# A change to a kernel

A Trainium2 kernel in Tile for eight cores. Each change is traced through the code before it is run; then its result is given, and at the end why.

## The inputs

From the reference program:

~~~python
kernel_name = 'mk_flamingo_gated_d1_seqx_r8_472787'
~~~

The reference program's inputs, by name, type and shape, before any split over the cores:

~~~text
x: bfloat16 [16, 128, 256]
fside_S2_0: bfloat16 [128]
ctx_2048: bfloat16 [16, 128, 256]
g_xattn: bfloat16 [1]
g_ffn: bfloat16 [1]
L0_xattn_k: bfloat16 [16, 256]
L0_ffn_Wr: bfloat16 [256, 8]
L0_ffn_We: bfloat16 [8, 256, 256]
L0_ffn_be: bfloat16 [8, 256]
~~~

## The kernel

This version passes the check below.

~~~python
import contextlib
from concourse import mybir
import concourse.bass as bass
from concourse.kernels.custom_comms.operand import DstId, remote_transfer
from concourse.libnrt import PhysicalAddress, get_dma_mask_from_physical, logical_to_physical_core_id
BF = mybir.dt.bfloat16
F32 = mybir.dt.float32
ALU = mybir.AluOpType
ACTF = mybir.ActivationFunctionType
ENG = mybir.EngineType
CORES = ("core_a", "core_b", "hbm")
P = 128
BIG = 3.0e38
def input_shard_spec():
    return {
        "x": (None, CORES, None),
        "ctx_2048": (None, CORES, None),
        "fside_S2_0": (CORES,),
        "L0_xattn_k": (CORES, None),
    }
def _phys(arm, rank):
    chip0 = arm.logical % 128 - arm.logical % 8
    return logical_to_physical_core_id(chip0 + rank, arm.node_id_4, trn_type="TRN2")
def _send_to_root(tc, cc, sem, land, res):
    for arm in tc.SwitchCoreId([ENG.Pool]):
        rank = arm.logical % 8
        root = _phys(arm, 0)
        mask = get_dma_mask_from_physical(arm.pa.phys, root)
        eng = [e for e in range(16) if mask >> e & 1]
        n = len(eng) // 8
        pnc = PhysicalAddress.from_phys(root).pnc
        cc.remote_dma_fused([
            remote_transfer(
                dst_ids=[DstId(rid=arm.pa.rid, pnc=pnc)],
                dma_engine_mask=sum(1 << e for e in eng[n * j:n * j + n]),
                remote_sem=sem.sem,
                src=res[16 * j:16 * j + 16, :],
                dst=land[16 * rank:16 * rank + 16, j, :],
            )
            for j in range(8)
        ])
        if rank == 0:
            total = 0
            for r in range(8):
                m = get_dma_mask_from_physical(_phys(arm, r), root)
                total += 8 * (m.bit_count() // 8)
            cc.wait_inc(sem, total, acquire=[land[:]])
def _store_root(tc, out, t, land):
    nc = tc.nc
    for arm in tc.SwitchCoreId([ENG.SP]):
        if arm.logical % 8 == 0:
            dst = out[:, :, :].rearrange("(t b) (r j) l -> t r b (j l)", t=2, j=8)[t]
            nc.sync.dma_start(out=dst, in_=land[:].rearrange("p j l -> p (j l)"))
def kernel(tc, ins, outs):
    nc = tc.nc
    x, ctx = ins["x"], ins["ctx_2048"]
    fs, kk = ins["fside_S2_0"], ins["L0_xattn_k"]
    gx, gf = ins["g_xattn"], ins["g_ffn"]
    Wr, We, be = ins["L0_ffn_Wr"], ins["L0_ffn_We"], ins["L0_ffn_be"]
    out = outs[0]
    R = range(2)
    PE, DVE, ACT, POOL = nc.tensor, nc.vector, nc.scalar, nc.gpsimd
    with contextlib.ExitStack() as es:
        sb = es.enter_context(tc.sbuf_pool(name="sb", bufs=1))
        ps = es.enter_context(tc.psum_pool(name="ps", bufs=1))
        def t_(name, shape, dt=BF):
            return sb.tile(shape, dt, name=name)
        def two(name, shape, dt=BF):
            return [t_(f"{name}{t}", shape, dt) for t in R]
        def misc(name, shape, dt=F32):
            return ps.tile(shape, dt, name=name, tag="misc", bufs=2)
        def bank(name, shape, dt=F32):
            return ps.tile(shape, dt, name=name, tag="y", bufs=4)
        es.enter_context(tc.manual_schedule(engines={ENG.PE, ENG.DVE, ENG.Activation, ENG.Pool, ENG.SP}))
        ident = t_("ident", [P, P])
        POOL.memset(ident[:], 0.0)
        POOL.affine_select(out=ident[:], in_=ident[:], compare_op=ALU.not_equal, fill=1.0, base=0, pattern=[[-1, P]], channel_multiplier=1)
        x_sb = t_("x_sb", [P, 2, 256])
        c_sb = t_("c_sb", [P, 2, 256])
        kpad = t_("kpad", [1, 2, 384])
        Tm = t_("Tm", [P, 640])
        g_sb = t_("g_sb", [P, 2])
        skip = t_("skip", [P, 1])
        wr_sb = t_("wr_sb", [P, 2, 8])
        be_sb = t_("be_sb", [8, 256])
        we_sb = [t_(f"we_sb{h}", [P, 2, 4, 256]) for h in R]
        DVE.memset(kpad[:, :, 0:128], 0.0)
        nc.sync.dma_start(out=x_sb[:], in_=x.rearrange("(t b) d l -> (b d) t l", t=2))
        ACT.dma_start(out=kpad[:, :, 128:384], in_=kk[:, :].unsqueeze(0))
        nc.sync.dma_start(out=c_sb[:], in_=ctx.rearrange("(t b) d l -> (b d) t l", t=2))
        ACT.preload_act_table(ACTF.Sigmoid)
        POOL.dma_start(out=g_sb[:, 0:1], in_=gx[:].unsqueeze(0).to_broadcast([P, 1]))
        POOL.dma_start(out=skip[:], in_=fs[:].unsqueeze(0).unsqueeze(2).to_broadcast([8, 16, 1]))
        POOL.dma_start(out=g_sb[:, 1:2], in_=gf[:].unsqueeze(0).to_broadcast([P, 1]))
        s = kpad[:, 0, 128:384]
        nc.sync.dma_start(out=Tm[:], in_=bass.AP(tensor=s.tensor, offset=s.offset, ap=[s.ap[0], [-1, P], [1, 640]]))
        nc.sync.dma_start(out=wr_sb[:], in_=Wr.rearrange("(c p) e -> p c e", p=P))
        for h in R:
            for c in R:
                nc.sync.dma_start(out=we_sb[h][:, c], in_=We[4 * h:4 * h + 4, 128 * c:128 * c + 128, :].rearrange("e p f -> p e f"))
        nc.sync.dma_start(out=be_sb[:], in_=be[:, :])
        land = two("land", [P, 8, 256])
        cc = es.enter_context(tc.collective(replica_groups=[list(range(8))], shared_outs=[l[:] for l in land], sems=2))
        warm = t_("warm", [P, 512])
        DVE.memset(warm[:], 0.0)
        eps = t_("eps", [P, 2], F32)
        mhalf = t_("mhalf", [P, 2], F32)
        DVE.memset(eps[:], 1e-5)
        DVE.memset(mhalf[:], -0.5)
        mx = two("mx", [P, 8], F32)
        for t in R:
            DVE.memset(mx[t][:], BIG)
        off = t_("off", [P, P])
        DVE.memset(off[:], -1.0 / 256)
        perm = t_("perm", [P, 8, 2, 8])
        DVE.tensor_copy(out=perm[:], in_=ident[:].rearrange("p (b h i) -> p i h b", h=2, i=8))
        permf = perm[:].rearrange("p i h b -> p (i h b)")
        cen = t_("cen", [P, P])
        DVE.tensor_scalar(out=cen[:], in0=ident[:], scalar1=-1.0 / 256, scalar2=None, op0=ALU.add)
        mr = t_("mr", [P, 16], F32)
        blk = t_("blk", [P, 16, 8])
        DVE.tensor_reduce(out=mr[:], in_=ident[:].rearrange("p (g i) -> p g i", i=8), axis=mybir.AxisListType.X, op=ALU.add)
        DVE.tensor_copy(out=blk[:], in_=mr[:].unsqueeze(2).to_broadcast([P, 16, 8]))
        junk = misc("junk", [P, 512])
        def filler(n, cols=512):
            for _ in range(n):
                PE.matmul(junk[:, 0:cols], lhsT=warm[:, 0:128], rhs=warm[:, 0:cols], start=True, stop=True)
        st = two("st", [P, 6], F32)
        mv1, ve1, rs1, rt1, sr1 = two("mv1", [P, 2], F32), *(two(n, [P, 1], F32) for n in ("ve1", "rs1", "rt1", "sr1"))
        xT, vT, cT, csT = (two(n, [P, 2, P]) for n in ("xT", "vT", "cT", "csT"))
        permr = two("permr", [P, P])
        xm, w, rc = (two(n, [P, 256]) for n in ("xm", "w", "rc"))
        kv = two("kv", [P, 2, 8, 8, 2, 8])
        prod = two("prod", [P, 2, 8, 8, 2, 8])
        tg = t_("tg", [P, 2], F32)
        tghn = t_("tghn", [P, 1], F32)
        bs = two("bs", [P, P])
        def stats1(t):
            DVE.bn_stats(out=st[t][:], in_=x_sb[:, t])
        def aggr1(t):
            DVE.bn_aggr(out=mv1[t][:], in_=st[t][:])
            DVE.tensor_scalar(out=ve1[t][:], in0=mv1[t][:, 1:2], scalar1=1e-5, scalar2=None, op0=ALU.add)
        def rstd1(t):
            POOL.tensor_tensor(out=rs1[t][:], in0=ve1[t][:], in1=mhalf[:, 0:1], op=ALU.pow)
            POOL.tensor_tensor(out=rt1[t][:], in0=rs1[t][:], in1=tg[:, 0:1], op=ALU.mult)
            POOL.tensor_tensor(out=permr[t][:], in0=permf, in1=rt1[t][:].to_broadcast([P, P]), op=ALU.mult)
        def perm_T(name, src, dst, copy, pool=bank, rhs=None):
            p = pool(name, [P, 2, P])
            for c in R:
                PE.matmul(p[:, c, :], lhsT=src[:, 128 * c:128 * c + 128], rhs=permf if rhs is None else rhs, start=True, stop=True)
            copy(out=dst[:], in_=p[:])
        def center(t, copy):
            p = bank(f"cenp{t}", [P, 2, P])
            for c in R:
                PE.matmul(p[:, c, :], lhsT=cen[:] if c == 0 else off[:], rhs=xT[t][:, 0, :], start=True, stop=False)
                PE.matmul(p[:, c, :], lhsT=off[:] if c == 0 else cen[:], rhs=xT[t][:, 1, :], start=False, stop=True)
            copy(out=vT[t][:], in_=p[:])
        def v4(a, c):
            return a[:, c].rearrange("p (i g) -> p i g", i=8)
        def v5(a, c):
            return a[:, c].rearrange("p (i h b) -> p i h b", i=8, h=2)
        def make_kv(eng, t, c):
            sh = [P, 8, 8, 16]
            eng.tensor_tensor(out=kv[t][:, c].rearrange("p i j h b -> p i j (h b)"), in0=v4(vT[t], c).unsqueeze(2).to_broadcast(sh),
                              in1=v4(cT[t], c).unsqueeze(1).to_broadcast(sh), op=ALU.mult)
        def conv(t, c, h):
            y = bank(f"y{t}{c}{h}", [P, 64, 8])
            def rhs(cc_):
                return kv[t][:, cc_, :, :, h, :].rearrange("p i j b -> p (i j) b")
            PE.matmul(y[:], lhsT=Tm[:, 384 * h:384 * h + 128], rhs=rhs(c), start=True, stop=(c == 0))
            if c == 1:
                PE.matmul(y[:], lhsT=Tm[:, 384 * h + 128:384 * h + 256], rhs=rhs(0), start=False, stop=True)
            return y
        def make_prod(t, c, h, y):
            DVE.tensor_tensor(out=prod[t][:, c, :, :, h, :], in0=y[:].rearrange("p (i j) b -> p i j b", i=8),
                              in1=v5(csT[t], c)[:, :, h, :].unsqueeze(2).to_broadcast([P, 8, 8, 8]), op=ALU.mult)
        def evac(t, c, h, y):
            ys = t_(f"ys{t}{c}{h}", [P, 64, 8])
            ACT.copy(out=ys[:], in_=y[:])
            return ys
        at = [ps.tile([P, 256], F32, name=f"at{t}") for t in R]
        def at_x(t):
            PE.matmul(at[t][:], lhsT=permf, rhs=x_sb[:, t], start=True, stop=False, skip_group_check=True)
        def at_skip(t):
            PE.matmul(at[t][:], lhsT=permf, rhs=rc[t][:], start=False, stop=False, skip_group_check=True)
        def at_sum(t, c):
            for i in range(8):
                PE.matmul(at[t][:, 128 * c:128 * c + 128], lhsT=prod[t][:, c, i].rearrange("p j h b -> p (j h b)"), rhs=ident[:],
                          start=False, stop=(c == 1 and i == 7), skip_group_check=True)
        def skip_v(t):
            POOL.tensor_tensor(out=xm[t][:], in0=x_sb[:, t], in1=mv1[t][:, 0:1].to_broadcast([P, 256]), op=ALU.subtract)
            POOL.tensor_tensor(out=w[t][:], in0=xm[t][:], in1=c_sb[:, t], op=ALU.mult)
            POOL.tensor_tensor(out=sr1[t][:], in0=skip[:], in1=rt1[t][:], op=ALU.mult)
            POOL.tensor_tensor(out=bs[t][:], in0=blk[:].rearrange("p g i -> p (g i)"), in1=sr1[t][:].to_broadcast([P, P]), op=ALU.mult)
        def skip_mm(t):
            sk = misc(f"sk{t}", [P, 256])
            PE.matmul(sk[:], lhsT=bs[t][:], rhs=w[t][:], start=True, stop=True)
            sks = t_(f"sks{t}", [P, 256])
            ACT.copy(out=sks[:], in_=sk[:])
            POOL.tensor_tensor(out=rc[t][:], in0=sks[:], in1=c_sb[:, t], op=ALU.mult)
        mv2, xc, xcT = two("mv2", [P, 2], F32), two("xc", [P, 256]), two("xcT", [P, 2, P])
        ve2, r0, r2 = (two(n, [P, 1], F32) for n in ("ve2", "r0", "r2"))
        wrn = t_("wrn", [P, 2, 8])
        fy, lgp = [[None] * 4 for _ in R], [None] * 2
        gate, gb = two("gate", [P, 8], F32), two("gb", [P, 8])
        def ffn_norm(t):
            DVE.bn_stats(out=st[t][:], in_=at[t][:])
            DVE.bn_aggr(out=mv2[t][:], in_=st[t][:])
            DVE.tensor_scalar(out=ve2[t][:], in0=mv2[t][:, 1:2], scalar1=1e-5, scalar2=0.25, op0=ALU.add, op1=ALU.mult)
            POOL.tensor_tensor(out=r0[t][:], in0=ve2[t][:], in1=mhalf[:, 0:1], op=ALU.pow)
            POOL.tensor_tensor(out=r2[t][:], in0=r0[t][:], in1=tghn[:], op=ALU.mult)
        def ffn_xc(t):
            ACT.activation(out=xc[t][:], in_=at[t][:], func=ACTF.Identity, bias=mv2[t][:, 0:1], scale=-1.0)
        def ffn_T(t):
            p = misc(f"xcTp{t}", [P, 2, P], BF)
            for c in R:
                PE.transpose(p[:, c, :], xc[t][:, 128 * c:128 * c + 128], ident[:])
            ACT.copy(out=xcT[t][:], in_=p[:])
        def ffn_lg(t):
            lgp[t] = misc(f"lg{t}", [P, 8])
            for c in R:
                PE.matmul(lgp[t][:], lhsT=xcT[t][:, c, :], rhs=wrn[:, c, :], start=(c == 0), stop=(c == 1))
        def ffn_mm(t, q):
            y = bank(f"f{t}{q}", [P, 2, 256])
            for c in R:
                PE.matmul(y[:].rearrange("p e f -> p (e f)"), lhsT=xcT[t][:, c, :],
                          rhs=we_sb[q // 2][:, c, 2 * (q % 2):2 * (q % 2) + 2].rearrange("p e f -> p (e f)"), start=(c == 0), stop=(c == 1))
            fy[t][q] = y
        def router(t):
            lg = lgp[t]
            m8, hs, d, sg, lr, mk, gm = (t_(f"{n}{t}", s, F32) for n, s in
                                         (("m8", [P, 8]), ("hs", [P, 1]), ("d", [P, 8]), ("sg", [P, 8]), ("lr", [P, 8]), ("mk", [P, 8]), ("gm", [P, 8])))
            DVE.max(out=m8[:], in_=lg[:])
            DVE.tensor_scalar(out=hs[:], in0=m8[:, 0:1], scalar1=m8[:, 1:2], scalar2=-0.5, op0=ALU.add, op1=ALU.mult)
            DVE.tensor_copy(out=mx[t][:, 0:2], in_=m8[:, 0:2])
            DVE.tensor_scalar(out=d[:], in0=lg[:], scalar1=hs[:], scalar2=None, op0=ALU.add)
            ACT.activation(out=sg[:], in_=d[:], func=ACTF.Sigmoid, scale=r0[t][:])
            DVE.match_replace(out=lr[:], in_to_replace=mx[t][:], in_values=lg[:], imm_value=3.2e38)
            DVE.tensor_scalar(out=mk[:], in0=lr[:], scalar1=3.1e38, scalar2=r2[t][:], op0=ALU.is_ge, op1=ALU.mult)
            DVE.tensor_tensor(out=gate[t][:], in0=mk[:], in1=sg[:], op=ALU.mult)
            POOL.tensor_scalar(out=gm[:], in0=lr[:], scalar1=3.1e38, scalar2=tg[:, 1:2], op0=ALU.is_ge, op1=ALU.mult)
            POOL.tensor_tensor(out=gb[t][:], in0=gm[:], in1=sg[:], op=ALU.mult)
        res, z, gT = two("res", [P, 256]), two("z", [P, 8, 256]), two("gT", [8, P])
        def z_act(t, e):
            ACT.activation(out=z[t][:, e], in_=fy[t][e // 2][:, e % 2], func=ACTF.Copy, scale=gate[t][:, e:e + 1])
        def z_dve(t, q):
            DVE.tensor_tensor(out=z[t][:, 2 * q:2 * q + 2], in0=fy[t][q][:], in1=gate[t][:, 2 * q:2 * q + 2].unsqueeze(2).to_broadcast([P, 2, 256]), op=ALU.mult)
        def bias_T(t):
            p = misc(f"gtp{t}", [8, P], BF)
            PE.transpose(p[:], gb[t][:], ident[:])
            DVE.tensor_copy(out=gT[t][:], in_=p[:])
            PE.matmul(at[t][:], lhsT=gT[t][:], rhs=be_sb[:], start=False, stop=False, skip_group_check=True)
        def comb(t, es_, last=None):
            for e in es_:
                PE.matmul(at[t][:], lhsT=ident[:], rhs=z[t][:, e], start=False, stop=(e == last), skip_group_check=True)
        filler(4)
        stats1(0)
        perm_T("xTp0", x_sb[:, 0], xT[0], ACT.copy)
        perm_T("xTp1", x_sb[:, 1], xT[1], DVE.tensor_copy)
        aggr1(0)
        ACT.activation(out=tg[:], in_=g_sb[:], func=ACTF.Tanh)
        rstd1(0)
        center(0, ACT.copy)
        stats1(1)
        aggr1(1)
        rstd1(1)
        perm_T("cTp0", c_sb[:, 0], cT[0], DVE.tensor_copy)
        center(1, ACT.copy)
        perm_T("cTp1", c_sb[:, 1], cT[1], ACT.copy)
        make_kv(DVE, 0, 0)
        perm_T("csTp0", c_sb[:, 0], csT[0], ACT.copy, misc, permr[0][:])
        make_kv(DVE, 0, 1)
        make_kv(POOL, 1, 1)
        DVE.tensor_scalar(out=tghn[:], in0=tg[:, 1:2], scalar1=-0.5, scalar2=None, op0=ALU.mult)
        make_kv(DVE, 1, 0)
        y = {}
        for h in R:
            y[0, 0, h] = conv(0, 0, h)
        perm_T("csTp1", c_sb[:, 1], csT[1], ACT.copy, misc, permr[1][:])
        for h in R:
            y[0, 1, h] = conv(0, 1, h)
        at_x(0)
        at_x(1)
        skip_v(0)
        skip_v(1)
        def prods(t, c):
            ys = evac(t, c, 1, y[t, c, 1])
            make_prod(t, c, 0, y[t, c, 0])
            make_prod(t, c, 1, ys)
        prods(0, 0)
        prods(0, 1)
        DVE.tensor_scalar(out=wrn[:], in0=wr_sb[:], scalar1=-1.0, scalar2=None, op0=ALU.mult)
        for h in R:
            y[1, 0, h] = conv(1, 0, h)
        at_sum(0, 0)
        for h in R:
            y[1, 1, h] = conv(1, 1, h)
        skip_mm(0)
        at_sum(0, 1)
        at_skip(0)
        prods(1, 0)
        ffn_norm(0)
        ffn_xc(0)
        prods(1, 1)
        ffn_T(0)
        skip_mm(1)
        at_sum(1, 0)
        ffn_lg(0)
        ffn_mm(0, 0)
        at_sum(1, 1)
        at_skip(1)
        ffn_mm(0, 1)
        router(0)
        ffn_norm(1)
        for q in (2, 3):
            ffn_mm(0, q)
        z_dve(0, 0)
        z_act(0, 2)
        ffn_xc(1)
        z_act(0, 3)
        ffn_T(1)
        z_act(0, 4)
        bias_T(0)
        ffn_lg(1)
        comb(0, (0, 1, 2, 3, 4))
        router(1)
        for e in range(5, 8):
            z_act(0, e)
        for q in range(2):
            ffn_mm(1, q)
        comb(0, (5, 6, 7), 7)
        ACT.copy(out=res[0][:], in_=at[0][:])
        for q in range(2, 4):
            ffn_mm(1, q)
        _send_to_root(tc, cc, cc.sems[0], land[0], res[0])
        _store_root(tc, out, 0, land[0])
        for q in R:
            z_dve(1, q)
        for e in range(4, 8):
            z_act(1, e)
        bias_T(1)
        comb(1, (0, 1, 4, 5, 2, 3, 6, 7), 7)
        ACT.copy(out=res[1][:], in_=at[1][:])
        _send_to_root(tc, cc, cc.sems[1], land[1], res[1])
        _store_root(tc, out, 1, land[1])
~~~

## The check

Each version is built for the chip and then run in the instruction-level simulator with its race detector on. The run must end, and the outputs must be finite and agree with the reference within bounds. A version can fail by a data race, a semaphore race, a deadlock, NaN or inf, wrong values, a read of memory that it has not written, or a refusal by the build. The simulator fills memory that was never written with NaN and refuses most reads of bytes that still belong to an earlier tile. Tile gives a tile its slot at its first write; tiles of one tag take their slots in the order in which the code first writes them, while other ready work may be reordered; a deadlock over slots is found when the kernel is built.

## Change 1, to the kernel above

~~~diff
--- before.py
+++ after.py
@@ -187,17 +187,20 @@
             for i in range(8):
                 PE.matmul(at[t][:, 128 * c:128 * c + 128], lhsT=prod[t][:, c, i].rearrange("p j h b -> p (j h b)"), rhs=ident[:],
                           start=False, stop=(c == 1 and i == 7), skip_group_check=True)
-        def skip_v(t):
+        def skip_xm(t):
             POOL.tensor_tensor(out=xm[t][:], in0=x_sb[:, t], in1=mv1[t][:, 0:1].to_broadcast([P, 256]), op=ALU.subtract)
+        def skip_w(t):
             POOL.tensor_tensor(out=w[t][:], in0=xm[t][:], in1=c_sb[:, t], op=ALU.mult)
+        def skip_bs(t):
             POOL.tensor_tensor(out=sr1[t][:], in0=skip[:], in1=rt1[t][:], op=ALU.mult)
             POOL.tensor_tensor(out=bs[t][:], in0=blk[:].rearrange("p g i -> p (g i)"), in1=sr1[t][:].to_broadcast([P, P]), op=ALU.mult)
+        sks = two("sks", [P, 256])
         def skip_mm(t):
             sk = misc(f"sk{t}", [P, 256])
             PE.matmul(sk[:], lhsT=bs[t][:], rhs=w[t][:], start=True, stop=True)
-            sks = t_(f"sks{t}", [P, 256])
-            ACT.copy(out=sks[:], in_=sk[:])
-            POOL.tensor_tensor(out=rc[t][:], in0=sks[:], in1=c_sb[:, t], op=ALU.mult)
+            ACT.copy(out=sks[t][:], in_=sk[:])
+        def skip_rc(t):
+            POOL.tensor_tensor(out=rc[t][:], in0=sks[t][:], in1=c_sb[:, t], op=ALU.mult)
         mv2, xc, xcT = two("mv2", [P, 2], F32), two("xc", [P, 256]), two("xcT", [P, 2, P])
         ve2, r0, r2 = (two(n, [P, 1], F32) for n in ("ve2", "r0", "r2"))
         wrn = t_("wrn", [P, 2, 8])
@@ -255,39 +258,45 @@
                 PE.matmul(at[t][:], lhsT=ident[:], rhs=z[t][:, e], start=False, stop=(e == last), skip_group_check=True)
         filler(4)
         stats1(0)
+        stats1(1)
         perm_T("xTp0", x_sb[:, 0], xT[0], ACT.copy)
+        aggr1(0)
+        aggr1(1)
         perm_T("xTp1", x_sb[:, 1], xT[1], DVE.tensor_copy)
-        aggr1(0)
+        skip_xm(0)
+        center(0, ACT.copy)
+        perm_T("cTp0", c_sb[:, 0], cT[0], DVE.tensor_copy)
+        center(1, ACT.copy)
         ACT.activation(out=tg[:], in_=g_sb[:], func=ACTF.Tanh)
         rstd1(0)
-        center(0, ACT.copy)
-        stats1(1)
-        aggr1(1)
+        perm_T("cTp1", c_sb[:, 1], cT[1], ACT.copy)
+        skip_w(0)
         rstd1(1)
-        perm_T("cTp0", c_sb[:, 0], cT[0], DVE.tensor_copy)
-        center(1, ACT.copy)
-        perm_T("cTp1", c_sb[:, 1], cT[1], ACT.copy)
         make_kv(DVE, 0, 0)
+        make_kv(DVE, 0, 1)
+        skip_bs(0)
+        skip_xm(1)
         perm_T("csTp0", c_sb[:, 0], csT[0], ACT.copy, misc, permr[0][:])
-        make_kv(DVE, 0, 1)
-        make_kv(POOL, 1, 1)
         DVE.tensor_scalar(out=tghn[:], in0=tg[:, 1:2], scalar1=-0.5, scalar2=None, op0=ALU.mult)
         make_kv(DVE, 1, 0)
         y = {}
         for h in R:
             y[0, 0, h] = conv(0, 0, h)
-        perm_T("csTp1", c_sb[:, 1], csT[1], ACT.copy, misc, permr[1][:])
         for h in R:
             y[0, 1, h] = conv(0, 1, h)
         at_x(0)
         at_x(1)
-        skip_v(0)
-        skip_v(1)
+        perm_T("csTp1", c_sb[:, 1], csT[1], ACT.copy, misc, permr[1][:])
+        skip_mm(0)
+        skip_rc(0)
+        skip_w(1)
+        skip_bs(1)
         def prods(t, c):
             ys = evac(t, c, 1, y[t, c, 1])
             make_prod(t, c, 0, y[t, c, 0])
             make_prod(t, c, 1, ys)
         prods(0, 0)
+        make_kv(DVE, 1, 1)
         prods(0, 1)
         DVE.tensor_scalar(out=wrn[:], in0=wr_sb[:], scalar1=-1.0, scalar2=None, op0=ALU.mult)
         for h in R:
@@ -295,16 +304,16 @@
         at_sum(0, 0)
         for h in R:
             y[1, 1, h] = conv(1, 1, h)
-        skip_mm(0)
+        at_skip(0)
         at_sum(0, 1)
-        at_skip(0)
+        skip_mm(1)
+        skip_rc(1)
         prods(1, 0)
         ffn_norm(0)
         ffn_xc(0)
         prods(1, 1)
+        at_sum(1, 0)
         ffn_T(0)
-        skip_mm(1)
-        at_sum(1, 0)
         ffn_lg(0)
         ffn_mm(0, 0)
         at_sum(1, 1)
~~~

### Trace

1. The hunks in order.
   - `skip_v` becomes `skip_xm`, `skip_w`, `skip_bs`. These touch `xm`, `w`, `sr1`, `bs` on Pool.
   - `sks` is hoisted to `two("sks", [P, 256])`. `skip_mm` keeps the matmul and the ACT copy, and `skip_rc` takes the Pool product into `rc`.
   - The prologue is reordered: `stats1(1)` and `aggr1(1)` come early, the centers move before the Tanh, and the `y`-tag tiles change order.
   - `make_kv(POOL, 1, 1)` becomes `make_kv(DVE, 1, 1)` after `prods(0, 0)`. `csTp1` and `skip_mm(0)` (tag `misc`) move to after `at_x`.
   - `at_skip(0)` moves before `at_sum(0, 1)`, `skip_mm(1)` moves up, and `at_sum(1, 0)` moves before `ffn_T(0)`.

2. Names and space. `two("sks", …)` yields tiles `sks0` and `sks1`, the same names, shapes and dtype as the old `t_(f"sks{t}", …)`, so SBUF does not grow. `skip_v` had two callers and both are deleted. `sks` is bound before `skip_mm` is called. PSUM is unchanged: 4 `y` banks, 2 `misc`, `at0`, `at1`, 8 in all.

3. Who writes before each moved read?
   - `skip_xm(0)` reads `mv1[0]`, and `aggr1(0)` precedes it. `skip_xm(1)` reads `mv1[1]`, and `aggr1(1)` precedes it.
   - `rstd1(0)` reads `ve1[0]` and `tg`. The Tanh line stands directly before it, and `g_sb` is filled by two DMAs issued much earlier.
   - `skip_w(0)` reads `xm[0]`. `skip_bs(0)` reads `rt1[0]` from `rstd1(0)`, plus `skip` and `blk`.
   - `skip_w(1)` and `skip_bs(1)` follow `skip_xm(1)` and `rstd1(1)`.
   - `st[t]` is one tile per t, so both `bn_stats` running before either `bn_aggr` overwrites nothing.

   Every read has its producer earlier in the code, so a dependency is recorded for each.

4. The `y` slots, 4 of them, in order of first write: 1 xTp0, 2 xTp1, 3 cenp0, 4 cTp0, 5 cenp1, 6 cTp1, 7 y000, 8 y001, 9 y010, 10 y011, 11 y100, 12 y101, 13 y110, 14 y111, then f00 on.
   - Tile 5 needs tile 1 released by the ACT copy into `xT[0]`, the first PSUM copy on ACT. That waits only for PE's xTp0.
   - Tile 6 needs the DVE copy of xTp1, which stands after the two aggregates and waits for PE's second transform only.
   - Tile 7 needs the ACT copy of cenp0, tile 8 the DVE copy of cTp0, tile 9 the ACT copy of cenp1, tile 10 the ACT copy of cTp1. All four are issued before the convs.
   - Tile 11 needs `make_prod(0,0,0)` and tile 12 the evac of y001. Both lie in `prods(0, 0)`.
   - Tiles 13 and 14 need `prods(0, 1)`, also earlier in the code.
   - Tile 15 (f00) needs `make_prod(1,0,0)`, and tile 16 the evac in `prods(1, 0)`. Tiles 17 and 18 need `prods(1, 1)`.

   Each release lies earlier in program order than the write that needs it.

5. The `misc` slots, 2 of them: 1 junk, 2 csTp0, 3 csTp1, 4 sk0, 5 sk1, 6 xcTp0, 7 lg0, 8 xcTp1, 9 gtp0, 10 lg1.
   - Tile 3 reuses junk, whose last access is `filler(4)`.
   - Tile 4 needs the csT0 copy, tile 5 the csT1 copy, tile 6 the sks0 copy, tile 7 the sks1 copy. All are ACT copies written earlier.
   - Tile 8 needs the xcT0 copy. Tile 9 needs the last readers of lg0, which are in `router(0)`, already issued.
   - Tile 10 needs the xcT1 copy, in `ffn_T(1)` before it.

   The swap of sk1 and xcTp0 breaks no chain.

6. Could the in-order queues form a cycle without slots? Take the new chain on Pool: `skip_rc(0)` stands before `skip_w(1)` and `skip_bs(1)`.
   - `skip_rc(0)` waits for ACT's `sks[0]`, which waits for PE's sk0, behind csTp1 on PE.
   - csTp1 needs `permr[1]`, written by `rstd1(1)`, earlier on Pool. sk0 needs `bs[0]` and `w[0]`, also earlier.
   - PE's `skip_mm(1)` needs `bs[1]`, later on Pool than `skip_rc(0)`, but PE reaches it after sk0.
   - PE also passes `at_sum(0, 1)` first, which needs `prods(0, 1)` on DVE behind `make_kv(DVE, 1, 1)`. That needs only `vT[1]` and `cT[1]`.
   - Pool then runs `skip_rc(1)` before the `r0` of `ffn_norm(0)`. `sks[1]` sits on ACT after evac(0,1) and before evac(1,0), and needs nothing later.

   Since every wait points backwards in one common code order, no cycle closes.

7. The moved kv half. `conv(1, 1, h)` reads `rhs(c)` from `kv[1][:, 1]` and `rhs(0)` from `kv[1][:, 0]`. `make_kv(DVE, 1, 1)` comes after `prods(0, 0)` and before `conv(1, 0, h)`, so it precedes both. Its operands are the shapes of `make_kv(DVE, 1, 0)`, all in SBUF and starting at partition 0. The Trainium skill's VectorE page warns of two SBUF inputs in different quadrants; here both start in quadrant 0. The page also says the DRAIN after every DVE op does not secure a same-engine read after write; these edges cross tiles that Tile tracks.

8. Accumulation in `at[0]`. `at_x(0)` with `start=True` writes all 256 columns and is the only start in that bank.
   - Then come `at_sum(0, 0)` on columns 0–127, `at_skip(0)` on 0–255, and `at_sum(0, 1)` on 128–255.
   - i=0, i=4 and i=7 all carry `start=False`; only c=1, i=7 carries stop. The Trainium skill's PSUM page says a matmul without the first flag adds where the bit is set and that the last flag has no observable effect.
   - So the sum is the same set of terms in another order.
   - `ffn_norm(0)` reads after `at_sum(0, 1)`, now the last contribution, and `at_skip(0)` is behind it on PE. Nothing is left out.

9. `at[1]`: `at_sum(1, 0)` now runs before `ffn_T(0)` and needs `prods(1, 0)`. `at_sum(1, 1)` and `at_skip(1)` keep their order, and `rc[1]` comes from the earlier `skip_rc(1)`. Would DVE reading `at[0]` collide with PE on `at[1]`? They are distinct tiles padded to separate banks, so no.

10. Engine legality. `skip_rc` on Pool reads `sks` and `c_sb`, both SBUF; PSUM tile `sk` is read by `ACT.copy` alone. No semaphore or collective line changes, and `res`, `land` and the two sends stay as they were.

11. Weighing. No fault was found. The riskiest new access is `at_skip(0)` ahead of `at_sum(0, 1)`, where PE now depends on `rc[0]` earlier. `skip_mm(0)` and `skip_rc(0)`, placed before `prods(0, 0)`, close it. The forecast is a pass, with a small rounding change only.

Verdict before the run: it passes the check (chance of passing: 93 in 100).

### Result

The version passed the check.

## Why change 1 passed

A near version read memory that it had not written, or went out of bounds:

~~~text
concourse.bass_interp.WorkerFailure: Worker process crashed during simulation: 1 (exit code 1), 2 (exit code 1), 3 (exit code 1), 4 (exit code 1), 5 (exit code 1), 6 (exit code 1), 7 (exit code 1), 8 (exit code 1)
Worker 1 raised RuntimeError: Attempt to read data for sbuf tensor tg_190 (id: 61) accessed memory that's uninitialized
(The other workers' errors are in this exception's `raised`, and on stderr.)
~~~

From that version to this one:

~~~diff
--- before.py
+++ after.py
@@ -265,9 +265,9 @@
         perm_T("xTp1", x_sb[:, 1], xT[1], DVE.tensor_copy)
         skip_xm(0)
-        rstd1(0)
         center(0, ACT.copy)
         perm_T("cTp0", c_sb[:, 0], cT[0], DVE.tensor_copy)
         center(1, ACT.copy)
         ACT.activation(out=tg[:], in_=g_sb[:], func=ACTF.Tanh)
+        rstd1(0)
         perm_T("cTp1", c_sb[:, 1], cT[1], ACT.copy)
         skip_w(0)
~~~

The most fragile spot is the rearranged prologue, where `rstd1(0)` and the Tanh that feeds it both move. `rstd1` reads `tg` in `in1=tg[:, 0:1]`, and the only writer of `tg` is `ACT.activation(out=tg[:], in_=g_sb[:], func=ACTF.Tanh)`. In the passing version that line stands directly before `rstd1(0)`, so Tile has a write to order the Pool read after.

The near version differs only in placing `rstd1(0)` after `skip_xm(0)`, ahead of both centers and the Tanh. Nothing earlier in its code writes `tg`, so no wait for the Tanh can arise; the activation becomes a later write. All eight workers crashed, and worker 1's message reports a read of `tg_190` as `uninitialized`. It names the tensor and not the instruction. The reader is the `rt1` product of `rstd1(0)`, since the other readers of `tg` (`rstd1(1)`, `tghn` and the `gm` line) all stand after the Tanh in that version as well.

The deciding rule, from the code and the message: a tile's writer must stand before its reader in the code, because a dependency is drawn only on accesses already traced. Other reads that the change touches, among them those of `xm`, `w`, `bs`, `sks`, `rc` and `kv[1][:, 1]`, also have their writers earlier.

On a chip. No chip run of this version is shown, and a pass in the simulator leaves that open.

The trace in hindsight. Step 3 decided it: it found the Tanh line "directly before" `rstd1(0)`, the very order that the near version breaks.

Step 1 is false where it says "the `y`-tag tiles change order": before and after, the first writes run xTp0, xTp1, cenp0, cTp0, cenp1, cTp1, then the conv tiles. Step 4's own list is right. The tag whose order changes is `misc`, where sk1 and xcTp0 swap, as step 5 says. Step 5's list stops one tile short: an eleventh, gtp1, follows lg1 and needs the copy into `gT[0]` in `bias_T(0)`, which lies earlier in the code. Step 8 is false where it puts `at_skip(0)` "behind" `at_sum(0, 1)` on PE: it stands ahead of it, as that step's own list has it, and both precede `ffn_norm(0)`.

Step 11 names `at_skip(0)` as the riskiest access; the near run points to the `tg` read instead. The pass settles, at the build, the slot chains of steps 4 and 5 and, for the simulator, the queue chain of step 6 and the reordered sum of step 8.

To carry over. When a manually scheduled prologue is reordered, check that each moved helper still stands after the line that writes every tile it reads, including small ones such as `tg` that another engine fills.
